# A change to a kernel

A Trainium2 kernel in raw Bass. Each change is traced through the code before it is run; then its result is given, and at the end why.

## The inputs

From the reference program:

~~~python
kernel_name = 'mk_early_fusion_d1_tok_img768_r4_f5ef48'
~~~

The reference program's inputs, by name, type and shape:

~~~text
x: float32 [16, 3, 224, 224]
txt: float32 [16, 128, 192]
L0_tok_W: float32 [192, 768]
L0_tok_b: float32 [192]
L0_tok_class_token: float32 [1, 192]
L0_tok_pos_embed: float32 [197, 192]
L0_attn_W_qkv: float32 [192, 576]
L0_attn_b_qkv: float32 [576]
L0_ffn_Wg: float32 [128, 192]
L0_ffn_e_bias: float32 [128]
L0_ffn_W_gate_up: float32 [128, 192, 928]
L0_ffn_W_down: float32 [128, 464, 192]
L0_ffn_Wsg: float32 [192, 928]
L0_ffn_Wsu: float32 [192, 928]
L0_ffn_Wsd: float32 [928, 192]
~~~

## The kernel

This version passes the check below. Parts that the changes do not touch are left out, as marked.

~~~python
import math
from contextlib import ExitStack
import concourse.bass as bass
from concourse import mybir
F32 = mybir.dt.float32
F32R = mybir.dt.float32r
BF16 = mybir.dt.bfloat16
I32 = mybir.dt.int32
WIDTH_OF = {F32: 4, F32R: 4, I32: 4, BF16: 2}
ALU = mybir.AluOpType
ACT = mybir.ActivationFunctionType
B = 16
NPATCH = 196
DIN = 768
KC = DIN // 128
# ... lines 16 to 18 left out
DA = 128
DB = D - DA
TXT = 128
IMG = NPATCH + 1
S = IMG + TXT
REST = IMG - 128 + 1
SPLIT_FROM = 4
SP = S + 1
T = B * S
TL = [128, 128, S - 256]
E = 128
# ... lines 30 to 32 left out
CAP = 192
CH = CAP // 2
F = 116
EM = I // F
# ... lines 37 to 48 left out
END = 3
# ... lines 50 to 56 left out
MORE = 2 * (E + 1)
AT = 3 * (E + 1)
ADD_TO = AT + E // 2
TABLES = ADD_TO + E // 2
SOFF = [0, S, S + (S - 128)]
# ... lines 62 to 67 stand in the diff
PIECE = 2 * IS // PIECES
SPLIT_AT = (2 + PIECES, 2 + PIECES + FM // 2)
EPS = 1e-5
SCALE = 2.5
ABOVE = 200.0
LOW = -3.0e38
ROUTED = -3.3e38
def wait(eng, sem, value):
    if isinstance(value, int) and value <= 0:
        return
    eng.wait_ge(sem, value)
def wait_apart(eng, passed, *waits):
    for sem, v in waits:
        if not isinstance(v, int) or v > 0:
            eng.wait_ge(sem, v)
            eng.sem_inc(passed, 1)
def by_turns(n):
    return bass.ds((n % 2) * 3, 3)
def build(nc, xp, txt, wtok, wgu, wdn, wsg, wsu, wsd, w_first, c_base, c_late,
          c_cum, c_up, c_ident, c_iota, c_ecol, c_rest, c_rest_col, c_tables, out):
    yw = nc.dram_tensor("yw_rows", (T + CAP, YW), F32, kind="Internal").ap()
    crow = nc.dram_tensor("count_rows", (E, B, SP), BF16, kind="Internal").ap()
    acc = out
    with ExitStack() as ctx:
        def keep(name, shape, dt=F32):
            return ctx.enter_context(nc.sbuf_tensor(name, shape, dt))
        def sem(name):
            return ctx.enter_context(nc.semaphore(name))
        psum = [ctx.enter_context(nc.psum_tensor(f"bank{i}", [128, 512], F32)) for i in range(8)]
# ... lines 97 to 102 left out
        countT = keep("countT", [E, SP], BF16)
# ... lines 104 to 110 left out
        class Region:
            def __init__(self, at):
                self.at = at
            def place(self, name, shape, dt=F32):
                here = self.at
                self.at = here + -(-math.prod(shape[1:]) * WIDTH_OF[dt] // 32) * 32
                return nc.alloc_sbuf_tensor_at(name, shape, dt, offset=here)
        sb = Region(start).place
        images = Region(start)
        sb = images.place
# ... lines 121 to 125 left out
        from_addend = images.at
# ... lines 127 to 129 left out
        first_at = images.at
        first = sb("first", [128, FIRST])
        from_step_15 = images.at
        qv_hi = sb("qv_hi", [128, 2, MC + D], F32R)
        qv_lo = sb("qv_lo", [128, 2, MC + D], F32R)
        y1 = sb("y1", [128, 3, D])
# ... lines 136 to 145 stand in the diff
        late = sb("late", [128, LATE])
        ones = sb("ones", [128, 128])
        iota = sb("iota", [128, E])
        up_strict = sb("up_strict", [128, 128])
        images_full = sb("images_full", [E, CAP])
# ... lines 151 to 159 left out
        y2_hiA = sb("y2_hiA", [128, SP], F32R)
        y2_loA = sb("y2_loA", [128, SP], F32R)
        y2_B = sb("y2_B", [128, SP], F32R)
        best = sb("best", [128, 3, 8])
        b_q = sb("b_q", [128, 2])
# ... lines 165 to 171 left out
        for i, y, hiA, loA, st in ((1, y1, y1_hiA, y1_loA, y1_B), (2, y2, y2_hiA, y2_loA, y2_B)):
            norm.append(dict(
                y=y, stats=sb(f"stats{i}", [128, 3, 6]), mv=sb(f"mv{i}", [128, 3, 2]), ve=sb(f"ve{i}", [128, 3]),
                rstd=sb(f"rstd{i}", [128, 3]), below=sb(f"below{i}", [128, 3]), shift=sb(f"shift{i}", [128, 3]),
                hiA=hiA, loA=loA, st=st,
# ... lines 177 to 179 left out
                s_hi=sem(f"y{i}T_hi_ready"), s_lo=sem(f"y{i}T_split"), bankA=psum[5 if i == 1 else 3],
                bankB=psum[6 if i == 1 else 4]))
        n1, n2 = norm
        from_counts = images.at
        g_hi = sb("g_hi", [128, 2, E], F32R)
        g_lo = sb("g_lo", [128, 2, E], F32R)
        cum = sb("cum", [128, 3, SP], BF16)
        over_patches_1 = Region(images.at).place
# ... lines 188 to 192 left out
        wt_hi = Region(first_at).place("wt_hi", [128, KC, D], F32R)
        zero = left[0:CH, :, :].rearrange("p t n -> p (t n)")[:, 0:YW]
        raw_tables = h1[0:1, :, :].rearrange("p t n -> p (t n)")[:, 0:TABLES]
        def first_part(at, cols, rows=128):
# ... lines 197 to 206 left out
        cum32 = raw_s[:, 0:3 * SP].rearrange("p (t c) -> p t c", t=3)
        chunks = Region(start)
        sb = chunks.place
        s_in_hi = sb("s_in_hi", [128, FM, WIDTH], F32R)
        s_in_lo = sb("s_in_lo", [128, FM, WIDTH], F32R)
        chunks.at = from_addend
# ... lines 213 to 219 left out
        experts = Region(max(chunks.at, from_step_15))
        sb = experts.place
# ... lines 222 to 230 left out
        weights_split = Region(from_end)
        sb = weights_split.place
# ... lines 233 to 235 left out
        over_raw = Region(raw_gu_at).place
        gu_lo = [over_raw(f"gu_lo{p}", [128, 2, 2 * I], F32R) for p in range(2)]
        over_down = Region(down_at).place
        down_lo = [over_down(f"down_lo{p}", [F, EM, D], F32R) for p in range(2)]
        inter_lo = Region(inter_at).place("inter_lo", [F, EM, CAP], F32R)
        lists = Region(max(weights_split.at, from_counts))
        sb = lists.place
# ... lines 243 to 247 left out
        place = sb("place", [128, 1])
# ... lines 249 to 252 left out
        le = sb("le", [CH, S], BF16)
        before = sb("before", [CH, 2])
# ... lines 255 to 263 left out
        top = Region(FROM_TOP)
        counts = [top.place(f"counts{p}", [128, SP], BF16) for p in range(2)]
        image = top.place("image", [128, CAP], BF16)
        assert max(lists.at, images.at) <= FROM_TOP, (lists.at, images.at)
        added_rows = Region(from_end).place("added_rows", [128, TILES, D])
        tok_ps, pv_ps, pv2_ps, lg_ps, ct_ps = psum[0], psum[1], psum[2], psum[3], psum[4]
# ... lines 270 to 276 stand in the diff
        w_in = [sem(f"w_in{i}") for i in range(PAIRS)]
        patch_0_in = [sem(f"patch_0_in{i}") for i in range(PAIRS)]
        text_in = [sem(f"text_in{i}") for i in range(2)]
        t1_1_in = sem("t1_1_in")
        base_in = sem("base_in")
        base_set = sem("base_set")
# ... lines 283 to 285 left out
        warm_set = sem("warm_set")
# ... lines 287 to 303 left out
        t1_in = sem("t1_in")
        t2_in = sem("t2_in")
        tok_mm = sem("tok_mm")
        h0_ready = sem("h0_ready")
        h0_txt = sem("h0_txt")
        qk_mm = sem("qk_mm")
# ... lines 310 to 316 stand in the diff
        pv_mm = sem("pv_mm")
        h1_ready = sem("h1_ready")
        lg_mm = sem("lg_mm")
        sig_ready = sem("sig_ready")
        choice_ready = sem("choice_ready")
        best_ready = sem("best_ready")
# ... lines 323 to 343 left out
        gu_ps = psum[0:2]
        xT_ps, dn_ps, cnt_ps = psum[2], psum[3], psum[4]
        sg_ps, su_ps, sd_ps = psum[5], psum[6], psum[7]
        def up_banks(m, alone):
            if alone == PACKED:
                bank = psum[PACKED_BANKS[m]]
                return bank[:, 0:AHEAD[0][1]], bank[:, AHEAD[0][1]:2 * AHEAD[0][1]]
            return gu_ps if alone and m % 2 else (sg_ps, su_ps)
        def down_bank(t, alone):
            if alone == END:
                return (psum[7], psum[3], psum[2])[t]
            if t % 2:
                return psum[2] if alone == PACKED else dn_ps if alone else su_ps
            return sd_ps
        def count_bank(n):
            return psum[1] if isinstance(n, int) and n == B - 2 else ct_ps
# ... lines 360 to 423 left out
        def tiles_before(o):
            if isinstance(o, int) and o <= N_AHEAD:
                return sum(t for _, _, t in AHEAD[:o])
            return AHEAD_TILES + (o - N_AHEAD) * TILES
        with nc.Block() as block:
            @block.sync
            def _(sp):
                def load_patches(n):
                    wait_apart(sp, passed, (tok_mm, n if not isinstance(n, int) or n > 2 else n - 1))
                    sp.dma_start(patches[:, :, 1:IMG], xp[n, :, :, :]).then_inc(patch_in, 16)
                def load_text(n):
                    wait_apart(sp, passed, (h0_ready, n if not isinstance(n, int) or n > 2 else n - 1))
                    sp.dma_start(addend[IMG - 128:128, 1, :], txt[n, 0:256 - IMG, :]).then_inc(t1_in, 16)
                    wait_apart(sp, passed, (h0_txt, n - 2))
                    sp.dma_start(txt2[0:TL[2], :], txt[n, 256 - IMG:TXT, :]).then_inc(t2_in, 16)
                def store_residual(n):
                    wait_apart(sp, passed, (h1_ready, n + 1))
                    rows = acc[bass.ds(n * S, S), :]
                    sp.dma_start(rows[0:256, :].rearrange("(t p) c -> p t c", p=128), h1[:, 0:2, :]).then_inc(h1_out, 16)
                    sp.dma_start(rows[256:S, :], h1[0:TL[2], 2, :]).then_inc(h1_out, 16)
                def store_rows(buf, n, cols, out_sem):
                    rows = yw[bass.ds(n * S, S), cols]
                    sp.dma_start(rows[0:256, :].rearrange("(t p) c -> p t c", p=128), buf[:, 0:2, :]).then_inc(out_sem, 16)
                    sp.dma_start(rows[256:S, :], buf[0:TL[2], 2, :]).then_inc(out_sem, 16)
# ... lines 448 to 453 left out
                def store_normed(n):
# ... lines 455 to 457 left out
                    for big, own in ((all_hiA, n2["hiA"]), (all_loA, n2["loA"]), (all_B, n2["st"])):
                        sp.dma_start(big[:, bass.ds(n * S, S)].bitcast(F32), own[:, 0:S].bitcast(F32)).then_inc(big_out, 16)
# ... lines 460 to 466 left out
                for n in range(2):
                    sp.dma_start(h0[0:TL[2], 3 * n + 2, :], txt[n, 256 - IMG:TXT, :]).then_inc(text_in[n], 16)
# ... lines 469 to 485 left out
                def load_shared(half, parts=range(3)):
                    for w, part, col in [columns[i] for i in parts]:
# ... lines 488 to 490 left out
                        else:
                            sp.dma_start(dst[0:DB, :], w[DA:D, part]).then_inc(s_in, 16)
                            sp.dma_start(dst[DB:128, :], w[DA:D, part]).then_inc(s_in, 16)
                def step(n, shared=None):
                    store_residual(n)
                    if not isinstance(n, int) or n < B - 3:
                        load(n + 3)
                    if not isinstance(n, int) or n > 0:
# ... lines 499 to 502 left out
                    if not isinstance(n, int) or n > 0:
# ... lines 504 to 529 left out
                def load_weights(j, n, first=False):
# ... lines 531 to 535 left out
                    sp.dma_start(raw[0:DB, 1, :], wgu[e, DA:D, :]).then_inc(raw_in[n % 2], 16)
                    sp.dma_start(raw[DB:128, 1, :], wgu[e, DA:D, :]).then_inc(raw_in[n % 2], 16)
# ... lines 538 to 578 left out
            def rstd_pool(pool, c, n):
                wait_apart(pool, passed, (c["s_mv"], n + 1))
                if isinstance(n, int) and n == 1:
# ... lines 582 to 589 left out
            def _(pool):
# ... lines 591 to 595 left out
                for own in (*counts, image):
                    pool.memset(own[:, :], 0.0)
                for c in norm:
                    pool.memset(c["mv"][:, :, :], 1.0)
                    for name in ("hiA", "loA", "st"):
# ... lines 601 to 609 left out
                def text_rows(n):
                    wait_apart(pool, passed, (h1_ready, n - 1), (t2_in, 16 * n - 16))
                    pool.tensor_copy(h0[0:TL[2], bass.ds((n % 2) * 3 + 2, 1), :].rearrange("p o c -> p (o c)"),
                                     txt2[0:TL[2], :]).then_inc(h0_txt, 1)
                def patch_low(n):
# ... lines 615 to 620 stand in the diff
                        text_rows(n + 2)
                    rstd_pool(pool, n2, n)
                    if not isinstance(n, int) or SPLIT_FROM <= n + 2 < B:
                        patch_low(n + 2)
# ... lines 625 to 633 stand in the diff
                    step(i)
                step(B - 2)
                step(B - 1)
                def get_tokens(j, n, first=False):
                    p = n % 2
# ... lines 639 to 682 left out
            def _(act):
                for i in range(PAIRS):
                    pair = slice(2 * i, 2 * i + 2)
# ... lines 686 to 692 left out
                act.activation(qv_hi[:, :, MC:MC + D], raw_v, ACT.Copy).then_inc(v_hi_set, 1)
                act.wait_ge(m_set, 1)
                for h in range(2):
                    ins = act.activation(qv_hi[:, h, 0:MC], m_ps[h][:, 0:MC], ACT.Copy)
                ins.then_inc(m_hi_set, 1)
                act.wait_ge(pool_set, 2)
                def turned(n):
# ... lines 700 to 708 stand in the diff
                    wait(act, lg_mm, n)
                    wait(act, big_out, 48 * n)
                    act.activation(n2["hiA"][:, 0:S], n2["bankA"][:, 0:S], ACT.Copy)
                    act.activation(n2["st"][0:DB, 0:S], n2["bankB"][0:DB, 0:S], ACT.Copy).then_inc(n2["s_hi"], 1)
                def normed(c, h, n):
# ... lines 714 to 716 left out
                        wait(act, y_out, 32 * n)
                    for t in range(3):
                        r = TL[t]
                        ins = act.activation(c["y"][0:r, t, 0:D], h[0:r, t, :], ACT.Identity,
                                             bias=c["shift"][0:r, t:t + 1], scale=c["rstd"][0:r, t:t + 1])
# ... lines 722 to 731 stand in the diff
                    act.activation(sig[:, 0:2, :], lg_ps[:, 0:2 * E].rearrange("p (t e) -> p t e", t=2), ACT.Sigmoid)
                    act.activation(sig[0:TL[2], 2, :], lg_ps[0:TL[2], 2 * E:3 * E], ACT.Sigmoid).then_inc(sig_ready, 1)
                def weights(n):
                    act.wait_ge(winv_ready, n + 1)
                    wait(act, w_out, 32 * n)
                    for t in range(3):
                        r = TL[t]
                        ins = act.activation(w_rows[0:r, t, :], w_raw[0:r, t, :], ACT.Identity, scale=w_inv[0:r, t:t + 1])
                    ins.then_inc(w_ready, 1)
                def counts(n):
# ... lines 742 to 745 left out
                    act.activation(countT[:, :], count_bank(n)[:, 0:SP], ACT.Relu, bias=now, scale=-1.0)
                    wait(act, full_ready, n - 1)
                    act.activation(after, count_bank(n)[:, SP - 1:SP], ACT.Identity, bias=now, scale=-1.0).then_inc(ct_ready, 1)
                def patch_hi(n):
                    act.wait_ge(patch_in, 16 * n - 16)
                    act.wait_ge(tok_mm, n)
                    act.activation(p_hi[:, :, :], patches[:, :, 128:128 + REST], ACT.Copy).then_inc(p_hi_ready, 1)
                def token_weights_hi():
                    act.activation(wt_hi[:, :, :], w_tok[:, :, :], ACT.Copy).then_inc(wt_hi_set, 1)
                def step(n, shared=None):
                    more = not isinstance(n, int) or n < B - 1
                    if more:
                        turned(n + 1)
                    if not isinstance(n, int) or SPLIT_FROM <= n + 2 < B:
                        patch_hi(n + 2)
                    if not isinstance(n, int) or n > 0:
# ... lines 762 to 764 left out
                    if isinstance(n, int) and n == 0:
                        normed(n2, h1, n)
                    if not isinstance(n, int) or n > 0:
# ... lines 768 to 771 left out
                    if not isinstance(n, int) or n < B - 2:
                        normed(n1, h0[:, by_turns(n + 2), :], n + 2)
                    if not isinstance(n, int) or n > 0:
                        weights(n - 1)
                    sigmoid(n)
                def shared_hi(half, i):
                    act.wait_ge(s_in, 48 + 96 * half)
                    cols = bass.ds(i * PIECE, PIECE)
                    act.activation(s_hi[:, half, cols], raw_s[:, cols], ACT.Copy).then_inc(s_hi_set, 1)
                def shared_down_hi(i):
                    act.wait_ge(s_down_in, 64)
                    rows = bass.ds(i * 2, 2)
                    act.activation(s_dn[:, rows, 0:D], raw_sd[:, rows, :], ACT.Copy).then_inc(sd_hi_set, 1)
                def shared_end_hi():
                    act.activation(s_dn[:, FM - 1, 0:D], raw_sd[:, FM - 1, :], ACT.Copy)
                    act.activation(s_dl[:, :], raw_sl[:, :], ACT.Copy).then_inc(sd_hi_set, 1)
                normed(n1, h0[:, by_turns(0), :], 0)
# ... lines 789 to 791 left out
                normed(n1, h0[:, by_turns(1), :], 1)
                act.wait_ge(late_in, 16)
                act.activation(g_hi[:, :, :], raw_g, ACT.Copy).then_inc(g_hi_set, 1)
# ... lines 795 to 803 left out
                def gu_part(j, n, h):
                    if h == 0:
                        act.wait_ge(raw_in[n % 2], arrivals(j, n, n % 2, 48))
                    act.activation(gu_hi[n % 2][:, h, :], raw_gu[n % 2][:, h, :], ACT.Copy).then_inc(gu_hi_ready, 1)
                def down_part(j, n):
                    act.wait_ge(down_in[n % 2], arrivals(j, n, n % 2, 16))
                    act.activation(down_hi[n % 2][:, :, :], down_w[n % 2][:, :, :], ACT.Copy).then_inc(down_hi_ready, 1)
                def inter_part(j, n, i):
                    act.wait_ge(inter_ready, 8 * j + 4 * n + 2 * i + 2)
                    own = slice(2 * i, 2 * i + 2)
                    act.activation(inter_hi[:, own, :], inter[:, own, :], ACT.Copy).then_inc(inter_hi_ready, 1)
                def split_x(j, n):
                    act.wait_ge(xT_mm, 2 * j + n + 1)
                    act.activation(x_hiA[:, :], xT_ps[:, 0:CAP], ACT.Copy)
                    act.activation(x_st[0:DB, :], xT_ps[0:DB, CAP:2 * CAP], ACT.Copy).then_inc(x_hi, 1)
# ... lines 819 to 829 left out
                def s_hi_part(o, width, m):
# ... lines 831 to 833 left out
                    if m < FM:
                        act.activation(s_in_hi[:, m, 0:width], s_inter[m % 2][:, 0:width], ACT.Copy).then_inc(s_hi_ready, 1)
                    else:
                        act.activation(s_last[0:LAST, 0:width], s_inter[m % 2][0:LAST, 0:width],
                                       ACT.Copy).then_inc(s_hi_ready, 1)
                        act.activation(s_last[2 * LAST:, 0:width], s_inter[m % 2][0:LAST, 0:width],
                                       ACT.Copy).then_inc(s_end_ready, 1)
                def s_half(o, so_far, width, tiles, t, alone=False, stores=None):
# ... lines 842 to 847 left out
                    act.activation(s_rows[0:r, t, :], down_bank(t, alone)[0:r, D:2 * D], ACT.Copy).then_inc(s_half_ready, 1)
# ... lines 849 to 975 left out
            def _(pe):
                def split_product(ps, a, w_hi, w_lo):
                    hiA, loA, st = a
                    passes = ((hiA, w_hi[0]), (hiA, w_lo[0]), (loA, w_hi[0]), (st, w_hi[1]), (st, w_lo[1]))
                    for i, (x, w) in enumerate(passes):
                        mm = pe.matmul(ps, x, w, start=i == 0, stop=i == 4)
                    return mm
                def tokens(n, t):
                    own = patches_1 if isinstance(n, int) and n == 1 else patches
                    if t == 0:
                        if own is patches_1:
# ... lines 987 to 990 left out
                    if t == 1 and (not isinstance(n, int) or n >= SPLIT_FROM):
# ... lines 992 to 994 left out
                        for c in range(KC):
                            pe.matmul(ps, p_hi[:, c, :], wt_hi[:, c, :], start=c == 0, stop=False)
                            pe.matmul(ps, p_hi[:, c, :], wt_lo[:, c, :], start=False, stop=False)
                            mm = pe.matmul(ps, p_lo[:, c, :], wt_hi[:, c, :], start=False, stop=c == KC - 1)
                    else:
                        for c in range(KC):
                            mm = pe.matmul(tok_ps[:, t * D:(t + 1) * D], own[:, c, t * 128:(t + 1) * 128],
                                           w_tok[:, c, :], start=c == 0, stop=c == KC - 1)
                    if t == 1:
                        mm.then_inc(tok_mm, 1)
                def turn(c, n, counted=None):
                    pe.wait_ge(c["s_y"], n + 1)
                    if c is n1:
# ... lines 1008 to 1011 left out
                    for t in range(3):
                        r, o = TL[t], t * 128
                        pe.transpose(c["bankA"][:, o:o + r], c["y"][0:r, t, 0:DA], ident[0:r, 0:r])
                    for t in range(3):
                        r, o = TL[t], t * 128
                        mm = pe.transpose(c["bankB"][0:DB, o:o + r], c["y"][0:r, t, DA:D], ident[0:r, 0:r])
                    mm.then_inc(c["s_T"], 1)
                def query(n):
                    pe.wait_ge(y1_A_split, n + 1)
                    wait(pe, sc_ready, 3 * n)
                    for ps, cols in ((qA_ps, slice(0, 128)), (qB_ps, slice(128, MC))):
                        passes = ((n1["hiA"], qv_hi[:, 0, cols]), (n1["hiA"], qv_lo[:, 0, cols]), (n1["loA"], qv_hi[:, 0, cols]),
                                  (n1["st"], qv_hi[:, 1, cols]), (n1["st"], qv_lo[:, 1, cols]))
                        for i, (x, w) in enumerate(passes):
                            if i == 3 and ps is qA_ps:
                                pe.wait_ge(n1["s_lo"], n + 1)
                            mm = pe.matmul(ps, w, x[:, :], start=i == 0, stop=i == 4)
                        mm.then_inc(qk_mm, 1)
                def value(n):
                    wait(pe, h1_ready, n)
                    for t in range(3):
                        r, o = TL[t], t * 128
                        data = (n1["hiA"][:, o:o + r], n1["loA"][:, o:o + r], n1["st"][:, o:o + r])
                        ps = pv_ps[0:r, t * D:(t + 1) * D] if t < 2 else pv2_ps[0:r, 0:D]
                        mm = split_product(ps, data, [qv_hi[:, h, MC:MC + D] for h in range(2)],
# ... lines 1037 to 1047 stand in the diff
                        pe.wait_ge(sc_ready, 3 * n + t + 1)
                        for q in range(t, 3):
                            r = TL[q]
                            ps = pv_ps[0:r, q * D:(q + 1) * D] if q < 2 else pv2_ps[0:r, 0:D]
                            c = SOFF[t] + (q - t) * 128
                            mm = pe.matmul(ps, scores[0:TL[t], c:c + r], v_sb[0:TL[t], t, :], start=t == 0, stop=t == q)
                    mm.then_inc(pv_mm, 1)
                def logits(n):
                    pe.wait_ge(n2["s_lo"], n + 1)
                    for t in range(3):
                        r, o = TL[t], t * 128
                        data = (n2["hiA"][:, o:o + r], n2["loA"][:, o:o + r], n2["st"][:, o:o + r])
                        mm = split_product(lg_ps[0:r, t * E:(t + 1) * E], data, [g_hi[:, h, :] for h in range(2)],
                                           [g_lo[:, h, :] for h in range(2)])
                    mm.then_inc(lg_mm, 1)
                def running_counts(n):
                    pe.wait_ge(chosen_ready, n + 1)
                    for t in range(3):
                        o = t * 128
                        mm = pe.matmul(count_bank(n)[:, o:SP], chosen[0:TL[t], t, :], cum[0:TL[t], t, o:SP], start=t == 0, stop=t == 2)
                    mm.then_inc(ct_mm, 1)
                def step(n):
                    more = not isinstance(n, int) or n < B - 1
                    ahead = not isinstance(n, int) or n < B - 2
                    if more:
                        turn(n1, n + 1)
                    begun = isinstance(n, int) and n == 0
# ... lines 1075 to 1081 left out
                    if not isinstance(n, int) or n > 0:
# ... lines 1083 to 1089 left out
                pe.wait_ge(warm_set, 1)
                for i in range(WARM):
                    pe.matmul(psum[7][:, 0:D], q_A[:, 0:128], q_A[:, 128:128 + D], start=True, stop=True)
                pe.wait_ge(pool_set, 1)
                for i in range(PAIRS):
                    pe.wait_ge(w_in[i], 16)
                    pe.wait_ge(patch_0_in[i], 16)
                    for t in range(2):
                        for c in range(2 * i, 2 * i + 2):
                            mm = pe.matmul(tok_0_ps[t], patches[:, c, t * 128:(t + 1) * 128],
                                           w_tok[:, c, :], start=c == 0, stop=c == KC - 1)
                mm.then_inc(tok_mm, 1)
# ... lines 1102 to 1105 left out
                for i, cols in enumerate((slice(0, 128), slice(128, MC))):
                    for k in range(2):
                        mm = pe.matmul(bias_ps[0:cols.stop - cols.start, i:i + 1], wk_T[k][:, cols], b_row[k],
                                       start=k == 0, stop=k == 1)
                mm.then_inc(m_set, 1)
# ... lines 1111 to 1113 left out
                turn(n1, 0)
# ... lines 1115 to 1125 left out
                def count_rows(j, n, h):
# ... lines 1127 to 1129 left out
                    pe.matmul(cnt_ps[0:CH, 0:SP], image[:, h * CH:(h + 1) * CH], counts[n % 2][:, :],
                              start=True, stop=True).then_inc(cnt_mm, 1)
                def turn_rows(j, n):
                    p = n % 2
                    pe.wait_ge(x_in[p], arrivals(j, n, p, 32))
                    for h in range(2):
                        pe.transpose(xT_ps[:, h * CH:(h + 1) * CH], x_rows[p][:, h, 0:DA], ident[0:CH, 0:CH])
                        mm = pe.transpose(xT_ps[0:DB, CAP + h * CH:CAP + (h + 1) * CH], x_rows[p][:, h, DA:D],
                                          ident[0:CH, 0:CH])
                    mm.then_inc(xT_mm, 1)
                def gate_up(j, n, m):
# ... lines 1141 to 1146 left out
                    for half in range(2):
                        cols = slice(half * I + m * F, half * I + (m + 1) * F)
                        ps = gu_ps[m % 2][0:F, half * CAP:(half + 1) * CAP]
                        passes = ((x_hiA, gu_hi[p][:, 0, cols]), (x_hiA, gu_lo[p][:, 0, cols]),
                                  (x_loA, gu_hi[p][:, 0, cols]), (x_st, gu_hi[p][:, 1, cols]),
                                  (x_st, gu_lo[p][:, 1, cols]))
                        for i, (x, w) in enumerate(passes):
                            mm = pe.matmul(ps, w, x[:, :], start=i == 0, stop=i == 4)
                    mm.then_inc(gu_mm, 1)
                def down(j, n, h):
# ... lines 1157 to 1162 left out
                    rows = slice(h * CH, (h + 1) * CH)
                    ps = dn_ps[0:CH, h * D:(h + 1) * D]
                    w_hi, w_lo = down_hi[n % 2], down_lo[n % 2]
                    for m in range(EM):
                        pe.matmul(ps, inter_hi[:, m, rows], w_hi[:, m, :], start=m == 0, stop=False)
                        pe.matmul(ps, inter_hi[:, m, rows], w_lo[:, m, :], start=False, stop=False)
                        mm = pe.matmul(ps, inter_lo[:, m, rows], w_hi[:, m, :], start=False, stop=m == EM - 1)
                    if h == 1:
                        mm.then_inc(dn_mm, 1)
                def s_up(o, data, width, m, alone=False, free=None):
# ... lines 1173 to 1180 left out
                    for col, r, ps, done in products:
                        cols = slice(col, col + r)
                        passes = ((data[0], s_hi[:, 0, cols]), (data[0], s_lo[:, 0, cols]), (data[1], s_hi[:, 0, cols]),
                                  (data[2], s_hi[:, 1, cols]), (data[2], s_lo[:, 1, cols]))
                        for i, (x, w) in enumerate(passes):
                            mm = pe.matmul(ps[0:r, 0:width], w, x, start=i == 0, stop=i == 4)
                        mm.then_inc(done, 1)
                def s_down(o, width, tiles, t, alone=False, parts=range(SM), bank_free=None):
# ... lines 1189 to 1207 left out
                    mm = pe.matmul(bank[0:r, 0:D], s_last[:, rows], s_dl[:, :], start=False, stop=alone != END)
                    if alone != END:
                        mm.then_inc(sd_mm, 1)
# ... lines 1211 to 1229 left out
                turn(n1, last)
# ... lines 1231 to 1265 left out
                for h in range(2):
                    mm = pe.transpose(dn_ps[0:CH, h * E:(h + 1) * E], images_full[:, h * CH:(h + 1) * CH], ident[:, :])
                mm.then_inc(full_turned, 1)
# ... lines 1269 to 1334 left out
                    down(j, 1, 1)
                with pe.Fori(0, pairs) as j:
                    together(j)
                wait_apart(pe, passed, (inter_ready, pairs * 8), (x_split, pairs * 2 + 1))
                with pe.Fori(first_k, BEHIND) as k:
                    s_alone(k + more_k + N_AHEAD, k * WIDTH + BASE, WIDTH, TILES, pairs * 2 + 1,
                            (k + more_k) * 16 + 16)
# ... lines 1342 to 1348 stand in the diff
                dve.tensor_tensor(addend[0:IMG - 128, 1, :], base[0:IMG - 128, 1, :], base[0:IMG - 128, 3, :],
                                  ALU.add).then_inc(base_set, 1)
                dve.wait_ge(base_set, 1)
                def stats(c, h, n):
                    for t in range(3):
                        ins = dve.bn_stats(c["stats"][0:TL[t], t, :], h[0:TL[t], t, :])
                    ins.then_inc(c["s_stats"], 1)
                    wait_apart(dve, passed, (c["s_stats"], n + 1))
                    if isinstance(n, int) and n == 1:
                        dve.wait_ge(c["s_ve"], n)
                    for t in range(3):
                        ins = dve.bn_aggr(c["mv"][0:TL[t], t, :], c["stats"][0:TL[t], t, :])
# ... lines 1361 to 1370 stand in the diff
                    dve.tensor_tensor(n2["loA"][:, 0:S], n2["bankA"][:, 0:S], n2["hiA"][:, 0:S].bitcast(F32), ALU.subtract)
                    dve.tensor_tensor(n2["st"][DB:128, 0:S], n2["bankB"][0:DB, 0:S], n2["st"][0:DB, 0:S].bitcast(F32),
                                      ALU.subtract).then_inc(n2["s_lo"], 1)
                def token_rows(n):
                    dve.wait_ge(tok_mm, n + 1)
                    if isinstance(n, int) and n == 0:
# ... lines 1377 to 1380 left out
                    elif isinstance(n, int) and n == 1:
# ... lines 1382 to 1389 left out
                    if isinstance(n, int) and n < 2:
                        dve.wait_ge(text_in[n], 16)
                    wait_apart(dve, passed, (h0_ready, n + 1), (h0_txt, n - 1))
                    stats(n1, h0[:, by_turns(n), :], n)
                def residual(n):
# ... lines 1395 to 1399 left out
                    dve.tensor_tensor(h1[0:TL[2], 2, :], pv2_ps[0:TL[2], 0:D],
                                      h0[0:TL[2], bass.ds((n % 2) * 3 + 2, 1), :].rearrange("p o c -> p (o c)"),
# ... lines 1402 to 1405 left out
                def values(n):
                    dve.wait_ge(v_mm, n + 1)
                    dve.tensor_tensor(v_sb[:, 0:2, :], pv_ps[:, 0:2 * D].rearrange("p (t c) -> p t c", t=2), b_v, ALU.add)
                    dve.tensor_tensor(v_sb[0:TL[2], 2, :], pv2_ps[0:TL[2], 0:D], b_v[0:TL[2], 0, :],
                                      ALU.add).then_inc(v_ready, 1)
                def decay(n):
                    for t in range(3):
                        r, w = TL[t], S - t * 128
                        dve.wait_ge(sc_mm, 3 * n + (3 if t else 1))
                        dve.tensor_tensor(scores[0:r, SOFF[t]:SOFF[t] + w], sc_ps[t][0:r, 0:w],
                                          mask[0:r, SOFF[t]:SOFF[t] + w], ALU.mult).then_inc(sc_ready, 1)
                def choices(n):
                    dve.wait_ge(sig_ready, n + 1)
                    dve.tensor_tensor(choice[:, 0:2, 0:E], sig[:, 0:2, :], e_bias, ALU.add)
                    dve.tensor_tensor(choice[0:TL[2], 2, 0:E], sig[0:TL[2], 2, :], e_bias[0:TL[2], 0, :],
                                      ALU.add).then_inc(choice_ready, 1)
                def best_of(n):
                    wait_apart(dve, passed, (choice_ready, n + 1))
                    for t in range(3):
                        r = TL[t]
# ... lines 1426 to 1430 left out
                    for t in range(3):
                        r = TL[t]
                        ins = dve.match_replace(left[0:r, t, :], best[0:r, t, :], choice[0:r, t, :], ROUTED)
                    ins.then_inc(left_ready, 1)
                def chosen_of(n):
# ... lines 1436 to 1438 left out
                    dve.tensor_tensor(chosen[0:TL[2], 2, :], left[0:TL[2], 2, 0:E], choice[0:TL[2], 2, 0:E],
# ... lines 1440 to 1444 left out
                def chosen_weights(n):
                    dve.wait_ge(chosen_ready, n + 1)
                    wait(dve, w_ready, n)
                    for t in range(3):
                        r = TL[t]
# ... lines 1450 to 1463 left out
                def step(n, shared=None):
                    ahead = not isinstance(n, int) or n < B - 2
                    more = not isinstance(n, int) or n < B - 1
                    behind = not isinstance(n, int) or n > 0
# ... lines 1468 to 1492 left out
                dve.tensor_tensor(qv_lo[:, :, MC:MC + D], raw_v, qv_hi[:, :, MC:MC + D].bitcast(F32), ALU.subtract)
                dve.wait_ge(m_hi_set, 1)
                for h in range(2):
                    dve.tensor_tensor(qv_lo[:, h, 0:MC], m_ps[h][:, 0:MC], qv_hi[:, h, 0:MC].bitcast(F32), ALU.subtract)
                dve.tensor_copy(b_q[:, 0:1], bias_ps[:, 0:1])
                dve.tensor_copy(b_q[0:MC - 128, 1:2], bias_ps[0:MC - 128, 1:2]).then_inc(qv_lo_set, 1)
# ... lines 1499 to 1507 left out
                dve.tensor_tensor(g_lo[:, :, :], raw_g, g_hi[:, :, :].bitcast(F32), ALU.subtract).then_inc(late_set, 1)
                def token_weights_lo():
                    dve.wait_ge(wt_hi_set, 1)
                    dve.tensor_tensor(wt_lo[:, :, :], w_tok[:, :, :], wt_hi[:, :, :].bitcast(F32), ALU.subtract).then_inc(wt_lo_set, 1)
                def shared_lo(half, i):
                    dve.wait_ge(s_hi_set, i + 1 + half * PIECES)
                    cols = bass.ds(i * PIECE, PIECE)
                    dve.tensor_tensor(s_lo[:, half, cols], raw_s[:, cols], s_hi[:, half, cols].bitcast(F32),
                                      ALU.subtract).then_inc(s_lo_set, 1)
# ... lines 1517 to 1545 left out
                def slot_images(j, n):
                    dve.wait_ge(cr_in[n % 2], arrivals(j, n, n % 2, 16))
                    wait(dve, cnt_mm, 4 * j + 2 * n)
                    own = counts[n % 2][0:B, :]
                    dve.tensor_scalar(reach[:, :], rest_row[:, :], own[:, 0:1], None, ALU.is_le).then_inc(reach_ready, 1)
# ... lines 1551 to 1573 left out
                def split_x(j, n):
                    dve.wait_ge(x_hi, 2 * j + n + 1)
                    dve.tensor_tensor(x_loA[:, :], xT_ps[:, 0:CAP], x_hiA[:, :].bitcast(F32), ALU.subtract)
                    dve.tensor_tensor(x_st[DB:128, :], xT_ps[0:DB, CAP:2 * CAP], x_st[0:DB, :].bitcast(F32),
                                      ALU.subtract).then_inc(x_split, 1)
                def gu_low(j, n, h):
                    dve.wait_ge(gu_hi_ready, 4 * j + 2 * n + h + 1)
                    dve.tensor_tensor(gu_lo[n % 2][:, h, :], raw_gu[n % 2][:, h, :], gu_hi[n % 2][:, h, :].bitcast(F32),
                                      ALU.subtract).then_inc(gu_split, 1)
                def down_low(j, n):
                    dve.wait_ge(down_hi_ready, 2 * j + n + 1)
                    dve.tensor_tensor(down_lo[n % 2][:, :, :], down_w[n % 2][:, :, :], down_hi[n % 2][:, :, :].bitcast(F32),
                                      ALU.subtract).then_inc(down_split, 1)
                def inter_low(j, n, i):
                    dve.wait_ge(inter_hi_ready, 4 * j + 2 * n + i + 1)
                    own = slice(2 * i, 2 * i + 2)
                    dve.tensor_tensor(inter_lo[:, own, :], inter[:, own, :], inter_hi[:, own, :].bitcast(F32),
                                      ALU.subtract).then_inc(inter_split, 1)
# ... lines 1592 to 1613 left out
                def s_lo_part(o, width, m):
# ... lines 1615 to 1618 left out
                    dve.tensor_tensor(lo_part, s_inter[m % 2][0:r, 0:width], hi_part.bitcast(F32),
                                      ALU.subtract).then_inc(s_lo_ready, 1)
# ... lines 1621 to 1821 left out
    at = np.minimum(np.arange(E // 2), BEHIND - 2) * WIDTH + BASE
    to = np.where(np.arange(E // 2) < BEHIND - 1, at, T + CAP)
# ... lines 1824 to 1847 left out
        at = k * QK_COLS
# ... lines 1849 to 1854 left out
    at = 2 * QK_COLS
# ... lines 1856 to 1870 left out
    at = SCOLS + 2 * E + CAP
# ... lines 1872 to 1895 left out
~~~

## The check

Each version is built for the chip and then run in the instruction-level simulator with its race detector on. The run must end, and the outputs must be finite and agree with the reference within bounds. A version can fail by a data race, a semaphore race, a deadlock, NaN or inf, wrong values, a read of memory that it has not written, or a refusal by the build. The simulator fills memory that was never written with NaN and refuses most reads of bytes that still belong to an earlier tile. The race detector takes semaphore waits and drains, with what follows from them, as order. Queue order serves between TensorE's matmuls and transposes, except in the row-tile case below; on another engine it does not order a compute instruction's write after an earlier compute instruction's read, whatever the distance. It also counts as data races, when nothing orders them, two engines on one PSUM bank and 32-partition quadrant, reads included; two matmuls from different row tiles of one tiling mode into one bank and quadrant; and two Pool instructions in which different Q7 cores both read or both write the same 16 partitions, the cores being counted from each operand's start partition. A wait on an engine's compute instruction covers its earlier compute instructions. Most reads of SBUF or PSUM bytes last written under another tensor's name are refused, padding included.

## Change 1, to the kernel above

~~~diff
--- before.py
+++ after.py
@@ -62,6 +62,7 @@
 SCOLS = S + (S - 128) + (S - 256)
 MC = D + 2
 QK_COLS = 2 * 128 + MC + 1
+QK_END = 97
 FIRST = 2 * QK_COLS + 4 * D
 LATE = SCOLS + 4 * E + CAP
 PIECES = 4
@@ -136,10 +137,14 @@
         y1_hiA = sb("y1_hiA", [128, SP], F32R)
         y1_loA = sb("y1_loA", [128, SP], F32R)
         y1_B = sb("y1_B", [128, SP], F32R)
-        yT_A = sb("yT_A", [128, S])
-        yT_B = sb("yT_B", [DB + 1, S])
-        q_A = sb("q_A", [128, S])
-        q_B = sb("q_B", [DB + 1, S])
+        y1_end = sb("y1_end", [QK_END, SP], F32R)
+        q_A_at = images.at
+        q_A = sb("q_A", [128, SP])
+        q_B = sb("q_B", [DB + 1, SP])
+        q_hiA = sb("q_hiA", [128, SP], F32R)
+        q_loA = Region(q_A_at).place("q_loA", [128, SP], F32R)
+        q_st = sb("q_st", [128, SP], F32R)
+        q_end = sb("q_end", [QK_END, SP], F32R)
         v_sb = sb("v_sb", [128, 3, D])
         scores = sb("scores", [128, SCOLS])
         from_end = images.at + 4 * SCOLS // 32 * 32
@@ -270,7 +275,7 @@
         tok_0_ps = (psum[0][:, 0:D], psum[5][:, 0:D])
         m_ps, bias_ps = (psum[1], psum[2]), psum[3]
         qA_ps, qB_ps = psum[7][:, 0:SP], psum[5][0:MC - 128, 0:SP]
-        sc_ps = [psum[6][:, 0:S], psum[7][:, 0:S - 128], psum[7][0:TL[2], S - 128:S - 128 + TL[2]]]
+        sc_ps = [psum[6][:, 0:SP], psum[7][:, 0:SP - 128], psum[7][0:TL[2], SP - 128:2 * SP - 128 - 256]]
         def turns(n):
             return room[:, bass.ds(n % 2, 1)], room[:, bass.ds((n + 1) % 2, 1)]
         passed = sem("passed")
@@ -310,7 +315,10 @@
         v_mm = sem("v_mm")
         y1_hiA_ready = sem("y1_hiA_ready")
         y1_A_split = sem("y1_A_split")
-        qk_ready = sem("qk_ready")
+        q_hiA_ready = sem("q_hiA_ready")
+        q_hiB_ready = sem("q_hiB_ready")
+        q_lo_ready = sem("q_lo_ready")
+        y1_end_ready = sem("y1_end_ready")
         v_ready = sem("v_ready")
         sc_mm = sem("sc_mm")
         sc_ready = sem("sc_ready")
@@ -615,6 +623,16 @@
                     pool.wait_ge(p_hi_ready, n - SPLIT_FROM + 1)
                     pool.tensor_tensor(p_lo[:, :, :], patches[:, :, 128:128 + REST], p_hi[:, :, :].bitcast(F32),
                                        ALU.subtract).then_inc(p_split, 1)
+                def query_low(n):
+                    pool.wait_ge(q_hiA_ready, n + 1)
+                    pool.tensor_tensor(q_loA[:, 0:S], q_A[:, 0:S], q_hiA[:, 0:S].bitcast(F32),
+                                       ALU.subtract).then_inc(q_lo_ready, 1)
+                    pool.wait_ge(q_hiB_ready, 2 * n + 1)
+                    pool.tensor_tensor(q_end[0:DB, 0:S], q_B[0:DB, 0:S], q_st[0:DB, 0:S].bitcast(F32),
+                                       ALU.subtract).then_inc(q_lo_ready, 1)
+                    wait_apart(pool, passed, (q_lo_ready, 3 * n + 2))
+                    pool.tensor_tensor(q_end[QK_END - 1:QK_END, 0:S], q_B[DB:DB + 1, 0:S],
+                                       q_end[DB:DB + 1, 0:S].bitcast(F32), ALU.subtract).then_inc(q_lo_ready, 1)
                 def step(n):
                     begun = isinstance(n, int) and n == 0
                     if begun:
@@ -625,9 +643,13 @@
                     if not isinstance(n, int) or n < B - 2:
                         if not begun:
                             text_rows(n + 2)
+                    if not isinstance(n, int) or n < B - 1:
+                        query_low(n + 1)
+                    if not isinstance(n, int) or n < B - 2:
                         rstd_pool(pool, n1, n + 2)
                 for n in range(2):
                     rstd_pool(pool, n1, n)
+                query_low(0)
                 step(0)
                 step(1)
                 with pool.Fori(2, B - 2) as i:
@@ -700,9 +722,8 @@
                     act.wait_ge(n1["s_T"], n + 1)
                     wait(act, v_mm, n)
                     wait(act, sc_mm, 3 * n)
-                    act.activation(yT_A[:, :], n1["bankA"][:, 0:S], ACT.Copy)
                     act.activation(n1["hiA"][:, 0:S], n1["bankA"][:, 0:S], ACT.Copy).then_inc(y1_hiA_ready, 1)
-                    act.activation(yT_B[0:DB, :], n1["bankB"][0:DB, 0:S], ACT.Copy)
+                    act.activation(y1_end[0:DB, 0:S], n1["bankB"][0:DB, 0:S], ACT.Copy).then_inc(y1_end_ready, 1)
                     act.activation(n1["st"][0:DB, 0:S], n1["bankB"][0:DB, 0:S], ACT.Copy).then_inc(n1["s_hi"], 1)
                 def split_hi(n):
                     act.wait_ge(n2["s_T"], n + 1)
@@ -722,10 +743,16 @@
                     ins.then_inc(c["s_y"], 1)
                 def q_evac(n):
                     act.wait_ge(qk_mm, 2 * n + 1)
-                    act.activation(q_A[:, :], qA_ps[:, 0:S], ACT.Identity, bias=b_q[:, 0:1]).then_inc(qk_ready, 1)
+                    act.activation(q_A[:, 0:S], qA_ps[:, 0:S], ACT.Identity, bias=b_q[:, 0:1])
+                    act.activation(q_hiA[:, 0:S], qA_ps[:, 0:S], ACT.Identity, bias=b_q[:, 0:1]).then_inc(q_hiA_ready, 1)
                     act.wait_ge(qk_mm, 2 * n + 2)
-                    act.activation(q_B[:, :], qB_ps[0:DB + 1, 0:S], ACT.Identity,
-                                   bias=b_q[0:DB + 1, 1:2]).then_inc(qk_ready, 1)
+                    dims, const = slice(0, DB), slice(DB, DB + 1)
+                    act.activation(q_B[:, 0:S], qB_ps[0:DB + 1, 0:S], ACT.Identity, bias=b_q[0:DB + 1, 1:2])
+                    act.activation(q_st[dims, 0:S], qB_ps[dims, 0:S], ACT.Identity, bias=b_q[dims, 1:2])
+                    act.activation(q_end[const, 0:S], qB_ps[const, 0:S], ACT.Identity,
+                                   bias=b_q[const, 1:2]).then_inc(q_hiB_ready, 1)
+                    act.activation(q_st[DB:128, 0:S], qB_ps[dims, 0:S], ACT.Identity,
+                                   bias=b_q[dims, 1:2]).then_inc(q_hiB_ready, 1)
                 def sigmoid(n):
                     act.wait_ge(lg_mm, n + 1)
                     wait(act, wraw_ready, 3 * n)
@@ -1037,11 +1064,16 @@
                                            [qv_lo[:, h, MC:MC + D] for h in range(2)])
                     mm.then_inc(v_mm, 1)
                 def score(n):
-                    pe.wait_ge(qk_ready, 2 * n + 2)
+                    pe.wait_ge(q_hiB_ready, 2 * n + 2)
+                    pe.wait_ge(y1_end_ready, n + 1)
                     for t in range(3):
                         r, o = TL[t], t * 128
-                        pe.matmul(sc_ps[t][0:r, :], yT_A[:, o:o + r], q_A[:, o:S], start=True, stop=False)
-                        pe.matmul(sc_ps[t][0:r, :], yT_B[:, o:o + r], q_B[:, o:S], start=False, stop=True).then_inc(sc_mm, 1)
+                        passes = ((n1["hiA"], q_hiA), (n1["loA"], q_hiA), (n1["st"], q_st), (n1["hiA"], q_loA), (y1_end, q_end))
+                        for i, (y, q) in enumerate(passes):
+                            if t == 0 and i == 3:
+                                pe.wait_ge(q_lo_ready, 3 * n + 3)
+                            mm = pe.matmul(sc_ps[t][0:r, :], y[:, o:o + r], q[:, o:SP], start=i == 0, stop=i == 4)
+                        mm.then_inc(sc_mm, 1)
                 def attend(n):
                     pe.wait_ge(v_ready, n + 1)
                     for t in range(3):
@@ -1342,7 +1374,11 @@
             @block.vector
             def _(dve):
                 dve.memset(q_A[:, :], 0.0).then_inc(warm_set, 1)
-                dve.memset(yT_B[DB:DB + 1, :], 1.0)
+                dve.memset(y1_end[DB:QK_END, :].bitcast(F32), 1.0)
+                dve.memset(q_end[DB:QK_END, :].bitcast(F32), 0.0)
+                dve.memset(q_end[0:DB, S:SP].bitcast(F32), 0.0)
+                for own in (q_hiA, q_st):
+                    dve.memset(own[:, S:SP].bitcast(F32), 0.0)
                 dve.wait_ge(base_in, 16)
                 dve.tensor_tensor(addend_1[0:IMG - 128, :], base[0:IMG - 128, 1, :], base[0:IMG - 128, 3, :], ALU.add)
                 dve.tensor_tensor(addend[:, 0, :], base[:, 0, :], base[:, 2, :], ALU.add)
@@ -1361,10 +1397,10 @@
                     ins.then_inc(c["s_mv"], 1)
                 def split_turned(n):
                     dve.wait_ge(y1_hiA_ready, n + 1)
-                    dve.tensor_tensor(n1["loA"][:, 0:S], yT_A[:, :], n1["hiA"][:, 0:S].bitcast(F32),
+                    dve.tensor_tensor(n1["loA"][:, 0:S], n1["bankA"][:, 0:S], n1["hiA"][:, 0:S].bitcast(F32),
                                       ALU.subtract).then_inc(y1_A_split, 1)
                     dve.wait_ge(n1["s_hi"], n + 1)
-                    dve.tensor_tensor(n1["st"][DB:128, 0:S], yT_B[0:DB, :], n1["st"][0:DB, 0:S].bitcast(F32),
+                    dve.tensor_tensor(n1["st"][DB:128, 0:S], n1["bankB"][0:DB, 0:S], n1["st"][0:DB, 0:S].bitcast(F32),
                                       ALU.subtract).then_inc(n1["s_lo"], 1)
                 def split_lo(n):
                     dve.wait_ge(n2["s_hi"], n + 1)
~~~

### Trace

1. The hunks, in order.
 - `QK_END = 97` is added.
 - SBUF: `yT_A` and `yT_B` go. `y1_end`, `q_hiA`, `q_st` and `q_end` come. `q_A` and `q_B` widen from S to SP columns. `q_loA` is placed at `q_A_at`, on the bytes of `q_A`.
 - PSUM: `sc_ps` widens by one column per tile in psum[6] and psum[7].
 - Semaphores: `qk_ready` is replaced by `q_hiA_ready`, `q_hiB_ready`, `q_lo_ready` and `y1_end_ready`.
 - Pool: `query_low` is defined, and called for 0 before the steps and for n+1 inside `step`.
 - ScalarE: `turned` writes `y1_end`; `q_evac` writes `q_A`, `q_hiA`, `q_B`, `q_st` and `q_end`.
 - TensorE: `score` makes five float32r passes over columns `o:SP`.
 - VectorE: new start memsets; `split_turned` reads bankA and bankB directly.

2. Shapes. S = 197 + 128 = 325, SP = 326 and TL = 128, 128, 69. The stacking of `st` in 0:DB and DB:128 implies DB = 64, D = 192 and MC = 194. Score widths are 326, 198 and 70. In psum[7], `sc_ps[1]` takes columns 0:198 and `sc_ps[2]` takes 198:268, since 2·326−384 = 268. Both fit one bank of 512 fp32. `decay` reads only w = 325, 197 and 69, so the extra column goes unused.

3. Does the sum equal y·q plus the constant? The passes give hiA·hiA, loA·hiA, the stacked hiB and loB against hiB twice, then hiA·loA. The last gives `y1_end` rows 0:64 (hiB) against q_end 0:64 (loB). Row 64 is 1 times the rounded constant, rows 65..95 are 1 times 0, and row 96 is 1 times the constant's remainder. The dropped lo·lo terms are small. The arithmetic holds.

4. Operand legality. Starts are 0, 64 and 96. The Pool operations touch SBUF only: `q_A`, `q_B`, `q_hiA`, `q_loA`, `q_st` and `q_end`. The PSUM reads are on ScalarE and VectorE, and each `split_turned` subtraction has one PSUM input, as the Trainium skill's PSUM page requires of VectorE. Nothing illegal appears.

5. Does `split_turned` collide with ScalarE in PSUM? bankA is psum[5] and bankB is psum[6]. VectorE reads psum[5] after `y1_hiA_ready`, while ScalarE has moved on to psum[6]. VectorE reads psum[6] only after `s_hi`, ScalarE's last read there. `query` waits on `y1_A_split` before writing psum[5], and on `n1["s_lo"]` before its fourth pass, hence before `score` writes psum[6]. Ordered.

6. Reuse across images. For image 1, `query(1)` waits `sc_ready` 3, so the scores of image 0 are complete. ScalarE then waits `qk_mm` 3 before rewriting `q_A`, `q_hiA`, and 4 before rewriting `q_st` and the constant row. Pool waits `q_hiA_ready` 2 before rewriting `q_loA`. For ScalarE writing `q_A` after Pool's read of image 0: `score(0)` waited `q_lo_ready` 3, and its completion feeds `sc_ready`. The middle image 7 repeats this with `sc_ready` 21 and `q_lo_ready` 21; the last, image 15, has 45 and 45. `turned(n+1)` waits `sc_mm` 3(n+1), so `y1_end` and `hiA` are not overwritten early.

7. Pool among itself. The third operation reads `q_end` row 64, written by ScalarE before `q_hiB_ready` 2n+1, and writes row 96. Its wait `q_lo_ready` 3n+2 makes the two earlier Pool operations complete, so different Q7 cores do not overlap. Each semaphore has one incrementing engine: ScalarE for the `q_hi` pair, two per image on `q_hiB_ready`, and Pool for `q_lo_ready`, three per image.

8. Deadlock? `query_low(0)` follows the two initial `rstd_pool` calls; it depends on `q_evac(0)`, whose call is in a left-out line. In `step(n)`, `query_low(n+1)` precedes `rstd_pool(n1, n+2)`, and image n+1's `y1` was normed on an earlier step. No cycle appears in the printed lines.

9. Space. Each [.., 326] fp32 tensor takes 1304 bytes, rounded to 1312; the old 325-column ones took 1300, also rounded to 1312. Two go and four come, `q_loA` adding nothing, so growth is 2624 bytes per partition. `images.at` and FROM_TOP cannot be formed from the printed lines.

10. Who writes each moving operand's padding column, index 325, read by `q[:, o:SP]`?
 - `q_hiA` and `q_st`: the loop `for own in (q_hiA, q_st): dve.memset(own[:, S:SP]...)`.
 - `q_end`: rows 64:97 by the whole-width memset, rows 0:64 by `q_end[0:DB, S:SP]`.
 - `q_loA`: the only printed writer under that name is `pool.tensor_tensor(q_loA[:, 0:S], ...)`, columns 0..324.

11. Question: is column 325 of `q_loA` covered some other way? Its bytes are those of `q_A[:, 325]`, written by `dve.memset(q_A[:, :], 0.0)` with zeros, under the name `q_A`. `q_evac` writes `q_A[:, 0:S]` only. The left-out lines are unchanged by the diff and cannot name the new `q_loA`. So at the fourth pass of `score(0)`, t = 0, `q_loA[:, 0:326]` includes one column last written under another tensor's name. The check refuses exactly that, padding included, although the value would be 0.0. For columns 0..324 the ownership is right: Pool rewrites them as `q_loA` after reading them as `q_A`.

12. Do the stationary sides share the problem? They stop at `o:o+r`, at most 325, and `y1_end` has rows 0:64 from ScalarE and 64:97 from the memset. The warm-up reads `q_A[:, 0:320]` under its own name. Only `q_loA` is exposed.

13. Weighing. Ordering and arithmetic hold in the printed lines. A space refusal is possible but not shown. The read of `q_loA` column 325 is certain on every schedule, at the first image's score. The forecast is a refused read of bytes that still belong to `q_A`.

Verdict before the run: it reads memory that it has not written, or goes out of bounds (chance of passing: 7 in 100).

### Result

The version read memory that it had not written, or went out of bounds.

~~~text
RuntimeError: Attempt to read data for sbuf tensor q_loA_68 (id: 38) accessed memory that's potentially conflicting with
  - q_A_65 (line 118, 
~~~

## Trying a fix

Steps 10 and 11 found it: `q_loA_68` (id 38) is the tensor read, and `q_A_65` owns the conflicting bytes, column 325. Its line 118 is the allocation in `place` after the added `QK_END` line; the message is cut there.

~~~diff
--- before.py
+++ after.py
@@ -1374,9 +1374,9 @@
             @block.vector
             def _(dve):
-                dve.memset(q_A[:, :], 0.0).then_inc(warm_set, 1)
+                dve.memset(q_A[:, 0:S], 0.0).then_inc(warm_set, 1)
                 dve.memset(y1_end[DB:QK_END, :].bitcast(F32), 1.0)
                 dve.memset(q_end[DB:QK_END, :].bitcast(F32), 0.0)
                 dve.memset(q_end[0:DB, S:SP].bitcast(F32), 0.0)
-                for own in (q_hiA, q_st):
+                for own in (q_hiA, q_loA, q_st):
                     dve.memset(own[:, S:SP].bitcast(F32), 0.0)
                 dve.wait_ge(base_in, 16)
~~~

Column 325 now gets its only write as `q_loA`, so no write-after-write on VectorE arises. The warm-up reads only columns 0:320 of `q_A`, and `query` waits on the later `y1_A_split`, which covers the memset. No count or space changes. The remaining risk is a hidden second fault: the Pool write at partition 96 by the first Q7 core, followed by `rstd_pool` without a printed wait on `q_lo_ready` 3n+3. Chance of passing: 77 in 100.

The patched version failed with a data race.

~~~text
RaceCondition: Serialization hazard (Pool instruction with Q7 core 0 reading SBUF partitions 64-79 then Pool instruction with Q7 core 4 reading SBUF partitions 64-79): the earlier instruction is Pool instruction #47 and engine Pool is only synchronized with Pool instructions through #46 when the current instruction issues; two Q7 cores both reading, or both writing, the same 16 SBUF partitions at the same time can corrupt data and hang the Pool engine (seen on trn2 hardware). Make the Pool engine wait for the earlier instruction's completion before it issues the current one.
Earlier instruction:
I-1098 :  PL TensorTensor out=[dt.float32r@q_end_70_set+31296:[[326, 1], [1, 325]]] in=[dt.float32@q_B_66_set+20864:[[326, 1], [1, 325]], dt.float32@q_end_70_set+20864:[[326, 1], [1, 325]]] op=AluOpType.subtract  update:S[q_lo_ready]++1
Current instruction:
[cut]
~~~

### A second try, on top of the first

The first fault is gone: the refused read of `q_loA` no longer shows, and a race that it hid does. The earlier instruction is Pool #47, the third subtraction of `query_low`. Its operands `q_B[DB:DB + 1]` and `q_end[DB:DB + 1]` start at partition 64, so core 0 serves partitions 64-79. An operand starting at partition 0 and reaching that far is served there by core 4. The existing wait for `q_lo_ready` 3n+2 covers only the two earlier subtractions; nothing waits for the third. The current instruction is cut, likely in `rstd_pool`. A wait for 3n+3 at the end of `query_low` counts this third increment and protects every caller, whichever Pool instruction follows. It also covers the write at partition 96, where core 0 stands in for core 6.

~~~diff
--- before.py
+++ after.py
@@ -634,4 +634,5 @@
                     pool.tensor_tensor(q_end[QK_END - 1:QK_END, 0:S], q_B[DB:DB + 1, 0:S],
                                        q_end[DB:DB + 1, 0:S].bitcast(F32), ALU.subtract).then_inc(q_lo_ready, 1)
+                    wait_apart(pool, passed, (q_lo_ready, 3 * n + 3))
                 def step(n):
                     begun = isinstance(n, int) and n == 0
~~~

Every later Pool instruction now issues after the third subtraction completes, and 3n+3 is exactly the count after image n: 3 for image 0, 48 for image 15. Pool waits only for its own issued work, so no cycle arises, and the next increment comes after the wait. No bytes or PSUM use change. A further hidden race in left-out lines, or wrong values not yet compared, remains possible. Chance of passing: 84 in 100.

The patched version passed the check.

The run confirms both repairs together under the check; the patched version was not run on a chip. The wait cures the Pool hazard and gives up the overlap of the third subtraction with the next Pool instruction. "Nothing waits for the third" is false as worded: `pe.wait_ge(q_lo_ready, 3 * n + 3)` does on TensorE, but it does not hold back Pool. Naming `rstd_pool` was a guess at left-out lines.

## Why change 1 failed

The first rule is the check's: most reads of bytes last written under another tensor's name are refused, padding included. Before the change `score` read `q_A[:, o:S]` under its own name, and `q_loA` did not exist. After the change, by the code, only the checker objects: column 325 held zero, and its product lands in the extra score column, which `decay` does not read. The repair settles ownership rather than arithmetic.

The second rule concerns two Pool instructions in which different Q7 cores both read, or both write, the same 16 partitions. The check counts the cores from each operand's start partition and takes waits as order, not Pool's queue. The Trainium skill's GPSIMD Engine Reference says that consecutive Pool instructions are no barrier between the cores. The message reports corrupt data and a hang as possible on trn2, so this hazard is real on the chip. Before the change Pool had no `query_low`, so the subtraction with operands at partitions 64 and 96 did not exist.

The trace in hindsight. The forecast was right for the first fault, and by the real cause: steps 10 and 11 followed column 325 of `q_loA` to the memset under `q_A`. The first result also shows that the build accepted the kernel, which closes the space doubt in step 9.

The trace missed the second fault, which the refusal hid. Step 7 compares only the three operations inside `query_low`. It does not set the last one, whose operands start at partitions 64 and 96, beside the Pool instruction that follows. Its conclusion, "so different Q7 cores do not overlap", is therefore false, and step 13 rests on it when it says that the ordering holds. The first try's forecast named that risk, and its run reported the race.

The patched version passed, so the ordering argued in steps 5, 6 and 8 raised no objection there. Step 8 still rests partly on left-out lines, the call of `q_evac(0)` and parts of the step bodies.

To carry over. When a tensor is placed on another's bytes, check for every column that an instruction reads, padding included, that the last write to it was under the reading name; for most reads a zero left there by the older name does not satisfy this check. When a Pool operand starts at another partition than its neighbours', check the Pool instructions after it, up to a wait that covers it, as well as those before it.
